# A change to a kernel

A Trainium2 kernel in raw Bass. Each change is traced through the code before it is run; then its result is given, and at the end why.

## The inputs

From the reference program:

~~~python
kernel_name = 'mk_conv_seq_d1_conv_nhwc192_r2_188ace'
~~~

The reference program's inputs, by name, type and shape:

~~~text
x: float32 [8, 64, 64, 96]
L0_conv_u_w: float32 [288, 96]
L0_conv_u_b: float32 [288]
L0_conv_v_w: float32 [288, 96]
L0_conv_v_b: float32 [288]
L0_conv_o_w: float32 [96, 288]
L0_conv_o_b: float32 [96]
L0_conv_rpe1_pos_w: float32 [256, 1]
L0_conv_rpe1_pos_b: float32 [256]
L0_conv_rpe1_lw: float32 [3, 256, 256]
L0_conv_rpe1_lb: float32 [3, 256]
L0_conv_rpe1_out_w: float32 [288, 256]
L0_conv_rpe1_out_b: float32 [288]
L0_conv_rpe2_pos_w: float32 [256, 1]
L0_conv_rpe2_pos_b: float32 [256]
L0_conv_rpe2_lw: float32 [3, 256, 256]
L0_conv_rpe2_lb: float32 [3, 256]
L0_conv_rpe2_out_w: float32 [288, 256]
L0_conv_rpe2_out_b: float32 [288]
~~~

## The kernel

This version passes the check below. Parts that the changes do not touch are left out, as marked.

~~~python
import itertools
import concourse.bass as bass
from concourse import mybir
from contextlib import ExitStack
IMAGES, HEIGHT, WIDTH, E = 8, 64, 64, 96
D = 288
RPE, LAYERS = 256, 3
EPS = 1e-8
P = 128
H = P // 2
NB = 4
STEPS = HEIGHT // 2
HALVES = IMAGES // NB
ALL_STEPS = HALVES * STEPS
KE = E + 1
NCH = D // E
UNIT = 8
UNITS = D // UNIT
RC = RPE // P
TOK = NB * P
CH = 4
CHUNKS = STEPS // CH
PAIRS = 4
STAGES = 3
EARLY = 256
ROOT_GUESS = 0x1FBD1DF5
def tno_kernel(nc, x, x_eT, u_wT, u_b, v_wT, v_b, o_wT, o_b, pos_w, pos_b, lwT, lb, out_wT, out_b, out):
    f32, f32r, i32 = mybir.dt.float32, mybir.dt.float32r, mybir.dt.int32
    ALU, ACT, AX = mybir.AluOpType, mybir.ActivationFunctionType, mybir.AxisListType
    ctx = ExitStack()
    with ctx:
        base = -(-nc.sbuf_base // 32) * 32
        def place(name, shape, offset, dtype=f32):
            return nc.alloc_sbuf_tensor_at(name, shape, dtype, offset=base + offset)
        V_BYTES = STEPS * D * NB * 4
        v = place("v", [P, STEPS * NB, D], 0)
        w_raw = place("w_raw", [KE, 2, D], 0)
        x_all = place("x_all", [P, STEPS, NB, E], V_BYTES - STEPS * NB * E * 4)
        R0 = 79104
        r_lw = place("r_lw", [P, 2, LAYERS, RC, RPE], R0)
        r_ow = place("r_ow", [P, 2, RC, D], R0 + 12288)
        r_ob = place("r_ob", [1, 2, D], R0 + 16896)
        V = V_BYTES
        U_BYTES = D * NB * 4
        u_in = place("u_in", [P, CH, NB, D], V)
        x_e = place("x_e", [E, 2, TOK], V + 18432)
        x_e1 = place("x_e1", [E, CH, TOK], V + 18432)
        XHL = [22528, 28160]
        xh = [place(f"xh{k}", [KE, TOK], V + XHL[k], f32r) for k in range(2)]
        xl = [place(f"xl{k}", [KE, TOK], V + XHL[k] + 2048, f32r) for k in range(2)]
        xa = [place(f"xa{k}", [P, NB, E], V + (26624, 49152)[k]) for k in range(2)]
        u_out = place("u_out", [P, NB, D], V + 32256)
        g = place("g", [KE, 2, NCH, TOK], V + 36864, f32r)
        g1 = [place(f"g1{k}", [KE, 2, NCH, TOK], V + 26624 + 12288 * k, f32r) for k in range(2)]
        x_n = place("x_n", [P, CH * NB, E], V + 18432)
        stage = [place(f"stage{k}", [P, 2, H, UNIT], V + U_BYTES * (2, 3, 1)[k]) for k in range(STAGES)]
        toepA = [place(f"toepA{k}", [P, UNIT, P], V + (50688, 40960)[k]) for k in range(2)]
        toepB = [place(f"toepB{k}", [P, UNIT, P], V + (28160, 32256)[k]) for k in range(2)]
        vt = [place(f"vt{k}", [P, UNIT, P], V + (36864, 45056)[k]) for k in range(2)]
        r_h = place("r_h", [P, 2, RC, P], V + 36864)
        r_sq = place("r_sq", [P, 2, RC, P], V + 38912)
        r_in = place("r_in", [P, 2, RC, P], V + 40960)
        x_sq = place("x_sq", [P, CH * NB, E], V + 43008)
        r_a = place("r_a", [P, 2, D], V + 50688)
        r_diag = place("r_diag", [P, 2, P], V + 52992)
        r_pos = place("r_pos", [P, P], V + 54016)
        r_ones = place("r_ones", [P, P], V + 54528)
        r_posi = place("r_posi", [P, P], V + 55040, i32)
        wo_raw = place("wo_raw", [KE, NCH, E], V + 55552)
        r_pw = place("r_pw", [P, 2, 2, RC], V + 32256)
        r_lb = place("r_lb", [P, 2, LAYERS, RC], V + 32288)
        K = V + 56704
        wv = place("wv", [KE, 2, D], K, f32r)
        wu = place("wu", [KE, 2, D], K + 2304, f32r)
        wo = place("wo", [KE, 2, NCH, E], K + 4608, f32r)
        ident = place("ident", [P, P], K + 6912)
        rn = place("rn", [P, ALL_STEPS * NB], K + 7424)
        n_tmp = place("n_tmp", [P, 3, CH * NB + 2], K + 8448)
        assert base + K + 8672 <= nc.sbuf_usable_end
        ps = ctx.enter_context(nc.psum_tensor("ps", [P, 8, 512], f32))
        X_BANK, O_BANK, Y_BANK = 6, 7, 4
        VT_BANK = 4
        SET_BANK = [0, 2]
        u_dram = nc.dram_tensor("u_dram", (HALVES, STEPS, P, D * NB), f32, kind="Internal").ap()
        a_dram = nc.dram_tensor("a_dram", (2, UNITS, P, UNIT), f32, kind="Internal").ap()
        def sem(name):
            return ctx.enter_context(nc.semaphore(name))
        x_all_loaded = sem("x_all_loaded")
        weights_loaded, wo_loaded, wo_split = sem("weights_loaded"), sem("wo_loaded"), sem("wo_split")
        w_split = sem("w_split")
        pos_loaded, rpe_loaded = sem("pos_loaded"), sem("rpe_loaded")
        zeroed, consts_ready, positions = sem("zeroed"), sem("consts_ready"), sem("positions")
# ... lines 93 to 96 left out
        xn_loaded, squared, norms_summed, norms_ready = (
            sem("xn_loaded"), sem("squared"), sem("norms_summed"), sem("norms_ready"))
# ... lines 99 to 101 left out
        projected, silu_done = sem("projected"), sem("silu_done")
        rows_set, g_rows_set = sem("rows_set"), sem("g_rows_set")
        ua_stored = [sem(f"ua_stored{k}") for k in range(2)]
        ub_stored = sem("ub_stored")
        u_loaded = [sem(f"u_loaded{k}") for k in range(CH)]
        ug_part, ug_ready, y_transposed = sem("ug_part"), sem("ug_ready"), sem("y_transposed")
        gh_ready, gl_ready = sem("gh_ready"), sem("gl_ready")
        o_projected, o_ready = sem("o_projected"), sem("o_ready")
        xe_loaded = [[sem(f"xe_loaded{h}{k}") for k in range((2, CH)[h])] for h in range(2)]
        o_stored = [[sem(f"o_stored{h}{k}") for k in range((2, CH)[h])] for h in range(2)]
        stage_loaded = [sem(f"stage_loaded{k}") for k in range(STAGES)]
        toepA_ready, toepB_ready = sem("toepA_ready"), sem("toepB_ready")
        vt_transposed, vt_ready = sem("vt_transposed"), sem("vt_ready")
        toep_zeroed = sem("toep_zeroed")
        columns_done, conv_done, conv_out = sem("columns_done"), sem("conv_done"), sem("conv_out")
        def wait(engine, semaphore, count):
            if isinstance(count, int) and count <= 0:
                return
            engine.wait_ge(semaphore, count)
        def chunks(engine, body, alone=1, after=None, tail=2):
            for c in range(alone):
                body(c, c == 0, False)
            if after:
                after()
            with engine.Fori(alone, CHUNKS - tail) as c:
                body(c, False, False)
            for c in range(CHUNKS - tail, CHUNKS):
                body(c, False, c == CHUNKS - 1)
        def conv_through(engine, half, unit):
            engine.wait_ge(conv_out, UNITS * half + unit + 1)
        block = ctx.enter_context(nc.Block())
        @block.sync
        def _(sp):
            def rows_of(half, step, steps, i):
                j, first = step // (STEPS // 2), STEPS * half + 2 * (step % (STEPS // 2))
                return x[first:first + 2 * steps].rearrange("s (q c) (j i e) -> j i c (s q) e", q=2, j=2, i=2)[j, i]
            def tokens_of(array, half, step):
                j, first = step // (STEPS // 2), STEPS * half + 2 * (step % (STEPS // 2))
                return array[first:first + 2].rearrange("s e (j m) -> j e s m", j=2)[j]
            def load_x_all(c):
                wait(sp, x_all_loaded, 32 * c)
                for i in range(2):
                    sp.dma_start(x_all[H * i:H * i + H, CH * c:CH * (c + 1)].rearrange("p s n e -> p (s n) e"),
                                 rows_of(0, CH * c, CH, i)).then_inc(x_all_loaded, 16)
            load_x_all(0)
            sp.dma_start(r_pw[:, 0], pos_w).then_inc(pos_loaded, 16)
            sp.dma_start(r_pw[:, 1], pos_b).then_inc(pos_loaded, 16)
            sp.dma_start(w_raw[0:E, 0], v_wT).then_inc(weights_loaded, 16)
            sp.dma_start(w_raw[E:KE, 0], v_b).then_inc(weights_loaded, 16)
            sp.dma_start(w_raw[0:E, 1], u_wT).then_inc(weights_loaded, 16)
            sp.dma_start(w_raw[E:KE, 1], u_b).then_inc(weights_loaded, 16)
            load_x_all(1)
            sp.dma_start(r_lb[:], lb).then_inc(rpe_loaded, 16)
            for n in range(2):
                sp.dma_start(r_lw[:, n], lwT[n].rearrange("l (c p) o -> p l c o", p=P)).then_inc(rpe_loaded, 16)
# ... lines 157 to 161 left out
            def store_a():
                sp.wait_ge(a_ready, 2)
                for n in range(2):
                    sp.dma_start(a_dram[n].rearrange("u k c -> k u c"),
                                 r_a[:, n].rearrange("p (u c) -> p u c", c=UNIT)).then_inc(a_stored, 16)
            def load_norms(j):
                sp.wait_ge(norms_summed, CHUNKS + j)
                for i in range(2):
                    sp.dma_start(x_n[H * i:H * i + H], rows_of(1, CH * j, CH, i)).then_inc(xn_loaded, 16)
            def load_xa(t, r):
                for i in range(2):
                    sp.dma_start(xa[r % 2][H * i:H * i + H], rows_of(1, t, 1, i)).then_inc(xa_loaded[r % 2], 16)
            def load_u(half, t, r):
                sp.dma_start(u_in[:, r % CH].rearrange("p n c -> p (n c)"),
                             u_dram[half, bass.ds(t, 1)].rearrange("s p m -> p (s m)")).then_inc(u_loaded[r % CH], 16)
            def store_u(half, t, source, stored):
                sp.wait_ge(silu_done, PAIRS * (STEPS * half + t) + PAIRS)
                sp.dma_start(u_dram[half, bass.ds(t, 1)].rearrange("s p m -> p (s m)"),
                             source.rearrange("p n c -> p (n c)")).then_inc(stored, 16)
            def load_xe(half, t, r):
                k = r % (2, CH)[half]
                sp.dma_start((x_e, x_e1)[half][:, k].rearrange("e (s m) -> e s m", s=2), tokens_of(x_eT, half, t)
                             ).then_inc(xe_loaded[half][k], 16)
            def store_out(half, t, r):
                k = r % (2, CH)[half]
                sp.wait_ge(o_ready, STEPS * half + t + 1)
                sp.dma_start(tokens_of(out, half, t), (x_e, x_e1)[half][:, k].rearrange("e (s m) -> e s m", s=2)
                             ).then_inc(o_stored[half][k], 16)
            def load_stage(half, n):
                k = n % STAGES
                if n >= STAGES:
                    sp.wait_ge(toepA_ready, 2 * (UNITS * half + n - STAGES + 1))
                    sp.wait_ge(toepB_ready, 2 * (UNITS * half + n - STAGES + 1))
                src = a_dram[0, n]
                runs = bass.AP(src.tensor, src.offset, [[UNIT, H], [UNITS * P * UNIT, 2], [1, H * UNIT]])
                for i in range(2):
                    sp.dma_start(stage[k][H * i:H * i + H].rearrange("p a k c -> p a (k c)"), runs
                                 ).then_inc(stage_loaded[k], 16)
            def after_networks():
                store_a()
                sp.wait_ge(a_stored, 32)
                load_stage(0, 0)
                load_stage(0, 1)
            def phase_a(c, first, last):
                if c + 3 < CHUNKS:
                    load_x_all(c + 3)
                for r in range(CH):
                    store_u(0, CH * c + r, u_in[:, r % 2], ua_stored[r % 2])
            for c in range(CHUNKS):
                if c == LAYERS + 1:
                    after_networks()
                phase_a(c, c == 0, c == CHUNKS - 1)
            def phase_c(half):
                if half == 0:
                    sp.wait_ge(ua_stored[1], 16 * (STEPS // 2))
                    load_norms(0)
                load_stage(half, 2)
                for n in range(STAGES, UNITS):
                    load_stage(half, n)
                    if half == 0 and n % 4 == 2 and n // 4 < CHUNKS:
                        load_norms(n // 4)
                    if n == 24:
                        if half == 0:
                            sp.wait_ge(ua_stored[0], 16 * (STEPS // 2))
                            load_xa(0, 0)
                            load_xa(1, 1)
                        else:
                            sp.wait_ge(ub_stored, 16 * STEPS)
                        load_u(half, 0, 0)
                if half:
                    for k in range(2):
                        sp.wait_ge(o_stored[0][k], 16 * (STEPS // 2))
                else:
                    sp.wait_ge(norms_summed, 2 * CHUNKS)
                for k in range((2, CH)[half]):
                    load_xe(half, k, k)
                for k in (2, 3, 1):
                    n = UNITS - STAGES + (2, 3, 1).index(k)
                    sp.wait_ge(toepA_ready, 2 * (UNITS * half + n + 1))
                    sp.wait_ge(toepB_ready, 2 * (UNITS * half + n + 1))
                    load_u(half, k, k)
            def phase_b0():
                sp.wait_ge(x_transposed, STEPS + 1)
                load_xa(2, 2)
                def body(c, first, last):
                    for r in range(CH):
                        t = CH * c + r
                        if not (first and r == 0) and not (last and r > 0):
                            sp.wait_ge(y_transposed, NCH * t)
                            load_u(0, t + 3, r + 3)
                        if t + 3 < STEPS:
                            sp.wait_ge(x_transposed, STEPS + t + 2)
                            load_xa(t + 3, r + 1)
                        if not first or r >= 2:
                            sp.wait_ge(o_stored[0][r % 2], 32 * c + 16 * (r // 2))
                            load_xe(0, t, r)
                        if not (first and r == 0):
                            store_out(0, t - 1, r + 1)
                        if t == STEPS - 1:
                            for n in range(2):
                                sp.wait_ge(y_transposed, NCH * (t + n))
                                load_stage(1, n)
                        store_u(1, t, u_out, ub_stored)
                for c in range(CHUNKS):
                    body(c, c == 0, c == CHUNKS - 1)
                store_out(0, STEPS - 1, STEPS - 1)
            def phase_b1():
                def body(c, first, last):
                    for r in range(CH):
                        t = CH * c + r
                        if not (first and r == 0) and not (last and r > 0):
                            sp.wait_ge(y_transposed, NCH * STEPS + NCH * t)
                            load_u(1, t + 3, r + 3)
                        if not (first and r < CH - 1) and not (last and r == CH - 1):
                            up = (r + 1) // CH
                            sp.wait_ge(o_stored[1][(r + 1) % CH], 16 * c + 16 * up)
                            load_xe(1, t + 1, r + 1)
                        if not first or r >= 2:
                            store_out(1, t - 2, r + 2)
# ... lines 281 to 288 left out
            for k in range(2):
                sp.wait_ge(o_stored[0][k], 16 * (STEPS // 2))
            for k in range(CH):
                sp.wait_ge(o_stored[1][k], 16 * (STEPS // CH))
        @block.gpsimd
        def _(pool):
            nc.gpsimd.memset(ident[:], 0.0).then_inc(zeroed, 1)
            nc.gpsimd.memset(r_ones[:], 1.0).then_inc(zeroed, 1)
            pool.wait_ge(zeroed, 2)
            nc.gpsimd.affine_select(out=ident[:], in_=ident[:], compare_op=ALU.not_equal, fill=1.0, base=0,
                                    pattern=[[-1, P]], channel_multiplier=1).then_inc(consts_ready, 1)
            nc.gpsimd.iota(r_posi[:], pattern=[[-1, P]], base=WIDTH - 1, channel_multiplier=0).then_inc(positions, 1)
            pool.wait_ge(positions, 1)
            nc.gpsimd.tensor_copy(r_pos[:], r_posi[:]).then_inc(positions, 1)
            def scale(xs, source, r):
                factor = rn[:, bass.ds(xs * NB, NB)].unsqueeze(2).to_broadcast([P, NB, E])
                nc.gpsimd.tensor_tensor(out=xa[r % 2][:], in0=source, in1=factor, op=ALU.mult).then_inc(x_scaled, 1)
            def scale_a0(t, c, r):
                pool.wait_ge(norms_ready, c + 1)
                wait(pool, x_transposed, t - 1)
                scale(t, x_all[:, bass.ds(t, 1)].rearrange("p s n e -> p (s n) e"), r)
            def scale_a1(t, loads, chunk, r):
                pool.wait_ge(norms_ready, CHUNKS + chunk + 1)
                pool.wait_ge(xa_loaded[r % 2], 32 * loads)
                scale(STEPS + t, xa[r % 2][:], r)
            def square(source, target):
                nc.gpsimd.tensor_tensor(out=target, in0=source, in1=source, op=ALU.mult).then_inc(squared, 1)
            def square_a0(c, r):
                if r == 0:
                    pool.wait_ge(x_all_loaded, 32 * (c + 1))
                    wait(pool, norms_summed, c)
                square(x_all[:, bass.ds(CH * c + r, 1)].rearrange("p s n e -> p (s n) e"),
                       x_sq[:, NB * r:NB * (r + 1)])
            def square_a1(j):
                pool.wait_ge(xn_loaded, 32 * (j + 1))
                square(x_n[:], x_n[:])
            for r in range(2):
# ... lines 326 to 328 left out
            def phase_a(c, first, last):
                for r in range(CH):
                    scale_a0(CH * c + r, c, r)
                    if first and r == 0:
                        square_a0(1, CH - 2)
                        square_a0(1, CH - 1)
                    if not (isinstance(c, int) and c >= CHUNKS - 2):
                        for k in ((), (0,), (1,), (2, 3))[r]:
                            square_a0(c + 2, k)
            chunks(pool, phase_a)
            def zero(tile, count):
                for k in range(2):
                    nc.gpsimd.memset(tile[H * k:H * k + H, :, H - H * k:P - H * k], 0.0).then_inc(toep_zeroed, 1)
                    pool.wait_ge(toep_zeroed, count + k + 1)
            pool.wait_ge(a_stored, 32)
            zero(toepA[0], 0)
            pool.wait_ge(norms_summed, CHUNKS)
            pool.wait_ge(x_scaled, STEPS)
            zero(toepA[1], 2)
            zero(toepB[1], 4)
            pool.wait_ge(projected, PAIRS * STEPS)
            zero(toepB[0], 6)
            for j in range(CHUNKS):
                square_a1(j)
            for t in range(2):
                scale_a1(t, 1, 0, t)
            def gate(half, t, r, loads, start=0, end=D):
                pool.wait_ge(u_loaded[r % CH], 16 * CHUNKS * half + 16 * loads)
                tile = u_in[:, r % CH, :, start:end]
                return nc.gpsimd.tensor_tensor(
                    out=tile, in0=tile, in1=v[:, bass.ds(t * NB, NB), start:end], op=ALU.mult)
            def open_b(half):
                conv_through(pool, half, EARLY // UNIT - 1)
                gate(half, 0, 0, 1, 0, EARLY).then_inc(ug_part, 1)
                conv_through(pool, half, UNITS - 1)
                pool.wait_ge(ug_part, half + 1)
                gate(half, 0, 0, 1, EARLY, D).then_inc(ug_ready, 1)
            open_b(0)
            def body0(c, first, last):
                for r in range(CH):
                    t = CH * c + r
                    if not (last and r == CH - 1):
                        gate(0, t + 1, r + 1, c + 1 + (r + 1) // CH).then_inc(ug_ready, 1)
                    if not (last and r >= CH - 2):
                        scale_a1(t + 2, 2 * c + (r // 2 + 2), c + (r + 2) // CH, r)
            chunks(pool, body0)
            pool.wait_ge(projected, 2 * PAIRS * STEPS)
            zero(toepB[0], 8)
            pool.wait_ge(o_projected, STEPS)
            zero(toepA[1], 10)
            pool.wait_ge(ub_stored, 16 * STEPS)
            zero(toepB[1], 12)
            open_b(1)
            def body1(c, first, last):
                for r in range(CH):
                    if not (last and r == CH - 1):
                        gate(1, CH * c + (r + 1), r + 1, c + 1 + (r + 1) // CH).then_inc(ug_ready, 1)
            chunks(pool, body1)
        @block.scalar
        def _(act):
            def high_x(xs, r, bank=X_BANK):
                act.wait_ge(x_transposed, xs + 1)
                wait(act, projected, PAIRS * (xs - 1))
                nc.scalar.copy(xh[r % 2][0:E], ps[0:E, bank]).then_inc(xh_ready, 1)
            def silu(xs, pair, target):
                act.wait_ge(projected, PAIRS * xs + (pair + 1))
                b = 2 * (pair % 2)
                nc.scalar.activation(target, ps[:, b:b + 2, 0:D], ACT.Silu).then_inc(silu_done, 1)
            def silu_v(half, t, pair):
                if half:
                    act.wait_ge(ug_ready, t + 1)
                silu(STEPS * half + t, pair, v[:, bass.ds(t * NB + 2 * pair, 2)])
            def silu_u(half, t, pair, tile, stored, count):
                wait(act, stored, count)
                silu(STEPS * half + t, 2 + pair, tile[:, 2 * pair:2 * pair + 2])
            def high_g(m, k, bank, tile, free):
                act.wait_ge(y_transposed, NCH * m + (k + 1))
                wait(act, o_projected, free)
                nc.scalar.copy(tile[0:E, 0, k], ps[0:E, bank]).then_inc(gh_ready, 1)
            high_x(0, 0)
            def phase_a(c, first, last):
                for r in range(CH):
                    t = CH * c + r
                    if not (last and r == CH - 1):
                        high_x(t + 1, r + 1)
                    for pair in range(2):
                        silu_v(0, t, pair)
                    for pair in range(2):
                        silu_u(0, t, pair, u_in[:, r % 2], ua_stored[r % 2], 32 * c + 16 * (r // 2))
            chunks(act, phase_a)
            def phase_c(half):
                def evacuate_vt(n):
                    N = UNITS * half + n
                    act.wait_ge(vt_transposed, N + 1)
                    wait(act, conv_done, N - 1)
                    nc.scalar.copy(vt[n % 2][:], ps[:, VT_BANK:VT_BANK + 2].rearrange("p b (c m) -> p (b c) m", m=P)
                                   ).then_inc(vt_ready, 1)
                def evacuate_y(n):
                    act.wait_ge(conv_done, UNITS * half + n + 1)
                    bank = SET_BANK[n % 2]
                    nc.scalar.copy(v[:, :, UNIT * n:UNIT * n + UNIT],
                                   ps[:, bank:bank + 2].rearrange("p b (c m) -> p m (b c)", m=P)).then_inc(conv_out, 1)
                evacuate_vt(0)
                for n in range(UNITS):
                    if n + 1 < UNITS:
                        evacuate_vt(n + 1)
                    elif half == 0:
                        high_x(STEPS, 0)
                    evacuate_y(n)
# ... lines 438 to 457 left out
            def body1(c, first, last):
                for r in range(CH):
                    t = CH * c + r
                    for k in range(NCH):
                        high_g(STEPS + t, k, NCH * (r % 2) + k, g1[r % 2], 0 if first and r < 2 else STEPS + t - 1)
# ... lines 463 to 467 left out
        def _(dve):
            links = [0]
            def link(instruction):
                links[0] += 1
                instruction.then_inc(dve_chain, 1)
                dve.wait_ge(dve_chain, links[0])
            def inverse(total, root, inv):
                ts, stt = nc.vector.tensor_scalar, nc.vector.scalar_tensor_tensor
                steps = [lambda: ts(root.bitcast(i32), total.bitcast(i32), 1, None, ALU.logical_shift_right),
                         lambda: ts(root.bitcast(i32), root.bitcast(i32), float(ROOT_GUESS), None, ALU.add)]
                for _ in range(3):
                    steps += [lambda: nc.vector.reciprocal(inv, root),
                              lambda: stt(out=inv, in0=inv, scalar=0.5, in1=total, op0=ALU.mult, op1=ALU.mult),
                              lambda: stt(out=root, in0=root, scalar=0.5, in1=inv, op0=ALU.mult, op1=ALU.add)]
                return steps + [lambda: ts(root, root, EPS, None, ALU.add)]
            def set_x_rows(k):
                nc.vector.memset(xh[k][E:KE].bitcast(f32), 1.0).then_inc(rows_set, 1)
                nc.vector.memset(xl[k][E:KE].bitcast(f32), 0.0).then_inc(rows_set, 1)
            for k in range(2):
                set_x_rows(k)
            dve.wait_ge(x_all_loaded, 32)
            for r in (2, 3):
                nc.vector.tensor_tensor(out=x_sq[:, NB * r:NB * (r + 1)], in0=x_all[:, r], in1=x_all[:, r],
                                        op=ALU.mult).then_inc(squared, 1)
            dve.wait_ge(pos_loaded, 2 * 16)
            dve.wait_ge(positions, 2)
            for n in range(2):
                for c in range(RC):
# ... lines 496 to 498 left out
            def norms(first_step, steps, batch, layer=None):
# ... lines 500 to 506 left out
                def piece(k):
                    if k == 0:
                        dve.wait_ge(norms_summed, batch + 1)
                        if layer is not None:
                            dve.wait_ge(rpe_summed, layer + 1)
# ... lines 512 to 521 left out
            def sum_squares(steps, x2, batch, squares):
                dve.wait_ge(squared, squares)
                nc.vector.reduce_sum(n_tmp[:, 0, 0:steps * NB], x2, axis=AX.X).then_inc(norms_summed, 1)
            def sum_a0(c):
                sum_squares(CH, x_sq[:], c, CH * (c + 1))
            def sum_a1(j):
                sum_squares(CH, x_n[:], CHUNKS + j, CH * CHUNKS + j + 1)
            def norms_a0(c, layer=None):
                return norms(CH * c, CH, c, layer)
            def norms_a1(j):
                return norms(STEPS + CH * j, CH, CHUNKS + j)
            def run(pieces):
                for piece in pieces:
                    piece()
            def rpe_square():
                nc.vector.tensor_tensor(out=r_sq[:], in0=r_h[:], in1=r_h[:], op=ALU.mult).then_inc(rpe_squared, 1)
            def rpe_norm(layer):
                dve.wait_ge(rpe_spread, layer + 1)
                for c in range(RC):
                    nc.vector.scalar_tensor_tensor(out=r_in[:, :, c], in0=r_h[:, :, c], scalar=0.0,
                                                   in1=ps[:, 4, 0:2 * P].rearrange("p (n k) -> p n k", n=2),
                                                   op0=ALU.max, op1=ALU.mult).then_inc(rpe_normed, 1)
            def rpe_finish(layer):
                if layer == 0:
                    dve.wait_ge(rpe_loaded, 7 * 16)
                dve.wait_ge(rpe_layer, layer + 1)
                for n in range(2):
                    if layer == LAYERS:
# ... lines 550 to 558 left out
            def low_x(xs, r, bank=X_BANK):
                dve.wait_ge(xh_ready, xs + 1)
                nc.vector.tensor_tensor(out=xl[r % 2][0:E], in0=ps[0:E, bank], in1=xh[r % 2][0:E].bitcast(f32),
                                        op=ALU.subtract).then_inc(xl_ready, 1)
            sum_a0(0)
            run(norms_a0(0))
            rpe_square()
            dve.wait_ge(weights_loaded, 4 * 16)
            for n, w in enumerate((wv, wu)):
                nc.vector.tensor_copy(w[:, 0], w_raw[:, n]).then_inc(w_split, 1)
                dve.wait_ge(w_split, 2 * n + 1)
                nc.vector.tensor_tensor(out=w[:, 1], in0=w_raw[:, n], in1=w[:, 0].bitcast(f32), op=ALU.subtract
                                        ).then_inc(w_split, 1)
            low_x(0, 0)
            def phase_a(c, first, last):
                networks = isinstance(c, int) and c <= LAYERS
                for r in range(CH):
                    if not (last and r == CH - 1):
                        low_x(CH * c + (r + 1), r + 1)
                    if r == 0 and not last:
                        pieces = norms_a0(c + 1, c if networks else None)
                    if r < 2 and not last:
                        half_way = len(pieces) // 2
                        run(pieces[half_way * r:half_way * (r + 1)])
                    if networks and r == 2:
                        rpe_norm(c)
                    if networks and r == 3:
                        rpe_finish(c)
                    if r == 3 and not (isinstance(c, int) and c >= CHUNKS - 2):
                        sum_a0(c + 2)
            sum_a0(1)
            chunks(dve, phase_a, LAYERS + 1)
            dve.wait_ge(wo_loaded, 2 * 16)
            for n, (w, raw) in enumerate(((wo[0:E], wo_raw[0:E]), (wo[E:KE, :, 0:1], wo_raw[E:KE, 0:1]))):
                nc.vector.tensor_copy(w[:, 0], raw).then_inc(wo_split, 1)
                dve.wait_ge(wo_split, 2 * n + 1)
                nc.vector.tensor_tensor(out=w[:, 1], in0=raw, in1=w[:, 0].bitcast(f32), op=ALU.subtract).then_inc(wo_split, 1)
            def phase_c(half):
                def toeplitz(axis, n):
                    N = UNITS * half + n
                    dve.wait_ge(stage_loaded[n % STAGES], 32 * ((UNITS // STAGES) * half + n // STAGES + 1))
                    for k in range(2):
                        rows = slice(H * k, H * k + H)
                        nc.vector.tensor_copy(
                            (toepA, toepB)[axis][n % 2][rows, :, rows],
                            stage[n % STAGES][rows, axis].rearrange("p k c -> p c k")[:, :, ::-1]
                        ).then_inc((toepA_ready, toepB_ready)[axis], 1)
                toeplitz(0, 0)
                if half:
                    add_x(0, STEPS - 1, STEPS - 1, 16 * (STEPS // 2))
                dve.wait_ge(projected, PAIRS * STEPS * (half + 1))
                toeplitz(1, 0)
                if half:
                    dve.wait_ge(o_projected, STEPS)
                toeplitz(0, 1)
                if half:
                    dve.wait_ge(ub_stored, 16 * STEPS)
                toeplitz(1, 1)
                for n in range(UNITS):
                    if n + 2 < UNITS:
                        dve.wait_ge(columns_done, UNITS * half + n + 1)
                        toeplitz(0, n + 2)
                    if half == 0 and n % 4 == 0 and n // 4 < CHUNKS:
                        sum_a1(n // 4)
                        pieces = iter(norms_a1(n // 4))
                    if half == 0:
                        run(itertools.islice(pieces, 4))
                    if n + 2 < UNITS:
                        dve.wait_ge(conv_done, UNITS * half + n + 1)
                        toeplitz(1, n + 2)
                if half == 0:
                    set_x_rows(0)
                    low_x(STEPS, 0)
            def set_rows(half, tiles):
                dve.wait_ge(conv_done, UNITS * (half + 1))
                for tile in tiles:
                    for k, value in enumerate((1.0, 0.0)):
                        nc.vector.memset(tile[E:KE, k, 0].bitcast(f32), value).then_inc(g_rows_set, 1)
            def low_g(m, k, bank, tile):
                dve.wait_ge(gh_ready, NCH * m + (k + 1))
                nc.vector.tensor_tensor(out=tile[0:E, 1, k], in0=ps[0:E, bank], in1=tile[0:E, 0, k].bitcast(f32),
                                        op=ALU.subtract).then_inc(gl_ready, 1)
            def add_x(half, t, r, loads):
                k = r % (2, CH)[half]
                tile = (x_e, x_e1)[half][:, k]
                dve.wait_ge(xe_loaded[half][k], loads)
                dve.wait_ge(o_projected, STEPS * half + t + 1)
                bank = O_BANK if half == 0 else 6 + r % 2
                nc.vector.tensor_tensor(out=tile, in0=ps[0:E, bank], in1=tile, op=ALU.add).then_inc(o_ready, 1)
# ... lines 648 to 661 left out
            def body1(c, first, last):
                for r in range(CH):
                    t = CH * c + r
                    if not first or r >= 2:
                        add_x(1, t - 2, r + 2, 16 * c + (16 if r >= 2 else 0))
                    for k in range(NCH):
                        low_g(STEPS + t, k, NCH * (r % 2) + k, g1[r % 2])
# ... lines 669 to 678 left out
        def _(pe):
            def rpe_part(layer, r):
# ... lines 681 to 696 left out
                elif r == 3:
                    pe.wait_ge(rpe_normed, RC * (layer + 1))
                    for n in range(2):
                        if layer < LAYERS:
# ... lines 701 to 711 left out
            SPLIT = ((0, 0), (1, 0), (0, 1))
            def transpose_x(xs, r, bank=X_BANK):
                pe.wait_ge(x_scaled, xs + 1)
                wait(pe, xl_ready, xs)
                for n in range(NB):
                    last = nc.tensor.transpose(ps[0:E, bank, n * P:(n + 1) * P], xa[r % 2][:, n], ident[:])
                last.then_inc(x_transposed, 1)
            def project(xs, r, pair):
                pe.wait_ge(xl_ready, xs + 1)
                wait(pe, silu_done, PAIRS * xs + (pair - 1))
                w = (wv, wu)[pair // 2]
                for n in range(2 * (pair % 2), 2 * (pair % 2) + 2):
                    for k, (xp, wp) in enumerate(SPLIT):
                        last = nc.tensor.matmul(ps[:, n, 0:D], (xh, xl)[xp][r % 2][:, n * P:(n + 1) * P],
                                                w[:, wp], start=(k == 0), stop=(k == len(SPLIT) - 1))
                last.then_inc(projected, 1)
            def transpose_g(half, t, r, k, bank, free):
                m = STEPS * half + t
                pe.wait_ge(ug_ready, m + 1)
                wait(pe, gl_ready, free)
                columns = ps[0:E, bank].rearrange("p (s i q c) -> p s q i c", s=2, i=2, q=2)
                for n in range(NB):
                    last = nc.tensor.transpose(columns[:, n // 2, n % 2], u_in[:, r % CH, n, k * E:(k + 1) * E], ident[:])
                last.then_inc(y_transposed, 1)
            def project_out(m, tile, bank, free, which=range(NCH)):
                for k in which:
                    if k == 0:
                        wait(pe, o_ready, free)
                    pe.wait_ge(gl_ready, NCH * m + (k + 1))
                    rows = KE if k == 0 else E
                    for s, (gp, wp) in enumerate(SPLIT):
                        last = nc.tensor.matmul(ps[0:E, bank], wo[0:rows, wp, k], tile[0:rows, gp, k],
                                                start=(k + s == 0), stop=(k == NCH - 1 and s == len(SPLIT) - 1))
                    if k == NCH - 1:
                        last.then_inc(o_projected, 1)
# ... lines 747 to 750 left out
            def phase_a(c, first, last):
                for r in range(CH):
                    t = CH * c + r
                    if not (last and r == CH - 1):
                        transpose_x(t + 1, r + 1)
                    if isinstance(c, int) and c <= LAYERS:
                        rpe_part(c, r)
                    for pair in range(PAIRS):
                        project(t, r, pair)
            chunks(pe, phase_a, LAYERS + 1)
            def phase_c(half):
                def transpose_v(n):
                    N = UNITS * half + n
                    wait(pe, vt_ready, N)
                    for c in range(UNIT):
                        last = nc.tensor.transpose(ps[:, VT_BANK + c // NB, (c % NB) * P:(c % NB + 1) * P],
                                                   v[:, :, UNIT * n + c], ident[:])
                    last.then_inc(vt_transposed, 1)
                def zeroed_for(n):
                    return ((2, 8), (4, 6)) if half == 0 else ((2, 10), (12, 14))
                def along_columns(n):
                    N = UNITS * half + n
                    if n < 2:
                        pe.wait_ge(toep_zeroed, zeroed_for(n)[n][0])
                    pe.wait_ge(toepA_ready, 2 * (N + 1))
                    if n >= 2:
                        conv_through(pe, half, n - 2)
                    for c in range(UNIT):
                        last = nc.tensor.matmul(ps[:, SET_BANK[n % 2] + c // NB, (c % NB) * P:(c % NB + 1) * P],
                                                toepA[n % 2][:, c], v[:, :, UNIT * n + c],
                                                start=(c % NB == 0), stop=False, skip_group_check=True)
                    last.then_inc(columns_done, 1)
                def along_rows(n):
                    N = UNITS * half + n
                    if n < 2:
                        pe.wait_ge(toep_zeroed, zeroed_for(n)[n][1])
                    pe.wait_ge(vt_ready, N + 1)
                    pe.wait_ge(toepB_ready, 2 * (N + 1))
                    for c in range(UNIT):
                        last = nc.tensor.matmul(ps[:, SET_BANK[n % 2] + c // NB, (c % NB) * P:(c % NB + 1) * P],
                                                vt[n % 2][:, c], toepB[n % 2][:, c],
                                                start=False, stop=True, skip_group_check=True)
                    last.then_inc(conv_done, 1)
                pe.wait_ge(silu_done, PAIRS * STEPS * (half + 1) - 2)
                transpose_v(0)
                for n in range(UNITS):
                    if n < 2:
                        pe.wait_ge(silu_done, PAIRS * STEPS * (half + 1) - 1 + n)
                    along_columns(n)
                    if n + 1 < UNITS:
                        transpose_v(n + 1)
                    elif half == 0:
                        transpose_x(STEPS, 0)
                    along_rows(n)
# ... lines 805 to 833 left out
            def body1(c, first, last):
                for r in range(CH):
                    t = CH * c + r
                    if first and r == 0:
                        conv_through(pe, 1, UNITS - 1)
                    for k in range(NCH):
                        transpose_g(1, t, r, k, NCH * (r % 2) + k, 0 if first and r < 2 else NCH * (STEPS - 2) + NCH * t + (k + 1))
                    if first and r == 1:
                        pe.wait_ge(g_rows_set, 6)
                    if not (first and r == 0):
                        project_out(STEPS + t - 1, g1[(r + 1) % 2], 6 + (r + 1) % 2, 0 if first and r < 3 else STEPS + t - 2)
# ... lines 845 to 849 left out
def kernel(**inputs):
# ... lines 851 to 870 left out
    for name, a in arrays.items():
        a = _np.ascontiguousarray(a)
        ins[f"in_{name}"] = a
        args.append(nc.dram_tensor(f"in_{name}", a.shape, _mybir.dt.from_np(a.dtype), kind="ExternalInput").ap())
    args.append(nc.dram_tensor("out_0", (ALL_STEPS, E, TOK), _mybir.dt.float32, kind="ExternalOutput").ap())
# ... lines 876 to 880 left out
~~~

## The check

Each version is built for the chip and then run in the instruction-level simulator with its race detector on. The run must end, and the outputs must be finite and agree with the reference within bounds. A version can fail by a data race, a semaphore race, a deadlock, NaN or inf, wrong values, a read of memory that it has not written, or a refusal by the build. The simulator fills memory that was never written with NaN and refuses most reads of bytes that still belong to an earlier tile.

## Change 1, to the kernel above

~~~diff
--- before.py
+++ after.py
@@ -45,17 +45,18 @@
         u_in = place("u_in", [P, CH, NB, D], V)
         x_e = place("x_e", [E, 2, TOK], V + 18432)
         x_e1 = place("x_e1", [E, CH, TOK], V + 18432)
-        XHL = [22528, 28160]
+        XHL = [22528, 32768]
         xh = [place(f"xh{k}", [KE, TOK], V + XHL[k], f32r) for k in range(2)]
         xl = [place(f"xl{k}", [KE, TOK], V + XHL[k] + 2048, f32r) for k in range(2)]
         xa = [place(f"xa{k}", [P, NB, E], V + (26624, 49152)[k]) for k in range(2)]
-        u_out = place("u_out", [P, NB, D], V + 32256)
+        u_out = place("u_out", [P, NB, D], V + 28160)
         g = place("g", [KE, 2, NCH, TOK], V + 36864, f32r)
         g1 = [place(f"g1{k}", [KE, 2, NCH, TOK], V + 26624 + 12288 * k, f32r) for k in range(2)]
-        x_n = place("x_n", [P, CH * NB, E], V + 18432)
-        stage = [place(f"stage{k}", [P, 2, H, UNIT], V + U_BYTES * (2, 3, 1)[k]) for k in range(STAGES)]
+        x_n = place("x_n", [P, CH * NB, E], V + 22528)
+        stage = [place(f"stage{k}", [P, 2, H, UNIT], V + U_BYTES * k) for k in range(STAGES)]
         toepA = [place(f"toepA{k}", [P, UNIT, P], V + (50688, 40960)[k]) for k in range(2)]
-        toepB = [place(f"toepB{k}", [P, UNIT, P], V + (28160, 32256)[k]) for k in range(2)]
+        toepB = [place(f"toepB{k}", [P, UNIT, P], V + (32768, 28672)[k]) for k in range(2)]
+        vc = [place(f"vc{k}", [P, UNIT, P], V + (13824, 18432)[k]) for k in range(2)]
         vt = [place(f"vt{k}", [P, UNIT, P], V + (36864, 45056)[k]) for k in range(2)]
         r_h = place("r_h", [P, 2, RC, P], V + 36864)
         r_sq = place("r_sq", [P, 2, RC, P], V + 38912)
@@ -67,8 +68,8 @@
         r_ones = place("r_ones", [P, P], V + 54528)
         r_posi = place("r_posi", [P, P], V + 55040, i32)
         wo_raw = place("wo_raw", [KE, NCH, E], V + 55552)
-        r_pw = place("r_pw", [P, 2, 2, RC], V + 32256)
-        r_lb = place("r_lb", [P, 2, LAYERS, RC], V + 32288)
+        r_pw = place("r_pw", [P, 2, 2, RC], V + 18432)
+        r_lb = place("r_lb", [P, 2, LAYERS, RC], V + 18464)
         K = V + 56704
         wv = place("wv", [KE, 2, D], K, f32r)
         wu = place("wu", [KE, 2, D], K + 2304, f32r)
@@ -77,6 +78,8 @@
         rn = place("rn", [P, ALL_STEPS * NB], K + 7424)
         n_tmp = place("n_tmp", [P, 3, CH * NB + 2], K + 8448)
         assert base + K + 8672 <= nc.sbuf_usable_end
+        def u_tile(half, r):
+            return u_out if half or r % 2 else u_in[:, 2]
         ps = ctx.enter_context(nc.psum_tensor("ps", [P, 8, 512], f32))
         X_BANK, O_BANK, Y_BANK = 6, 7, 4
         VT_BANK = 4
@@ -111,7 +114,7 @@
         o_stored = [[sem(f"o_stored{h}{k}") for k in range((2, CH)[h])] for h in range(2)]
         stage_loaded = [sem(f"stage_loaded{k}") for k in range(STAGES)]
         toepA_ready, toepB_ready = sem("toepA_ready"), sem("toepB_ready")
-        vt_transposed, vt_ready = sem("vt_transposed"), sem("vt_ready")
+        vc_ready, vt_transposed, vt_ready = sem("vc_ready"), sem("vt_transposed"), sem("vt_ready")
         toep_zeroed = sem("toep_zeroed")
         columns_done, conv_done, conv_out = sem("columns_done"), sem("conv_done"), sem("conv_out")
         def wait(engine, semaphore, count):
@@ -200,46 +203,45 @@
             def after_networks():
                 store_a()
                 sp.wait_ge(a_stored, 32)
-                load_stage(0, 0)
-                load_stage(0, 1)
+                for n in range(2):
+                    load_stage(0, n)
             def phase_a(c, first, last):
                 if c + 3 < CHUNKS:
                     load_x_all(c + 3)
                 for r in range(CH):
-                    store_u(0, CH * c + r, u_in[:, r % 2], ua_stored[r % 2])
+                    store_u(0, CH * c + r, u_tile(0, r), ua_stored[r % 2])
             for c in range(CHUNKS):
                 if c == LAYERS + 1:
                     after_networks()
                 phase_a(c, c == 0, c == CHUNKS - 1)
             def phase_c(half):
                 if half == 0:
-                    sp.wait_ge(ua_stored[1], 16 * (STEPS // 2))
+                    sp.wait_ge(ua_stored[0], 16 * (STEPS // 2))
                     load_norms(0)
-                load_stage(half, 2)
+                    load_stage(0, 2)
                 for n in range(STAGES, UNITS):
                     load_stage(half, n)
                     if half == 0 and n % 4 == 2 and n // 4 < CHUNKS:
                         load_norms(n // 4)
-                    if n == 24:
-                        if half == 0:
-                            sp.wait_ge(ua_stored[0], 16 * (STEPS // 2))
-                            load_xa(0, 0)
-                            load_xa(1, 1)
+                if half == 0:
+                    sp.wait_ge(norms_summed, 2 * CHUNKS)
+                    load_xa(0, 0)
+                    load_xa(1, 1)
+                for k in range(STAGES):
+                    n = UNITS - STAGES + k
+                    sp.wait_ge(toepA_ready, 2 * (UNITS * half + n + 1))
+                    sp.wait_ge(toepB_ready, 2 * (UNITS * half + n + 1))
+                    if k == 0:
+                        if half:
+                            sp.wait_ge(ub_stored, 16 * STEPS)
                         else:
-                            sp.wait_ge(ub_stored, 16 * STEPS)
-                        load_u(half, 0, 0)
-                if half:
-                    for k in range(2):
-                        sp.wait_ge(o_stored[0][k], 16 * (STEPS // 2))
-                else:
-                    sp.wait_ge(norms_summed, 2 * CHUNKS)
+                            sp.wait_ge(ua_stored[1], 16 * (STEPS // 2))
+                    load_u(half, k, k)
+                sp.wait_ge(columns_done, UNITS * half + UNITS - 1)
+                load_u(half, 3, 3)
+                sp.wait_ge(columns_done, UNITS * half + UNITS)
                 for k in range((2, CH)[half]):
                     load_xe(half, k, k)
-                for k in (2, 3, 1):
-                    n = UNITS - STAGES + (2, 3, 1).index(k)
-                    sp.wait_ge(toepA_ready, 2 * (UNITS * half + n + 1))
-                    sp.wait_ge(toepB_ready, 2 * (UNITS * half + n + 1))
-                    load_u(half, k, k)
             def phase_b0():
                 sp.wait_ge(x_transposed, STEPS + 1)
                 load_xa(2, 2)
@@ -258,8 +260,8 @@
                         if not (first and r == 0):
                             store_out(0, t - 1, r + 1)
                         if t == STEPS - 1:
-                            for n in range(2):
-                                sp.wait_ge(y_transposed, NCH * (t + n))
+                            sp.wait_ge(y_transposed, NCH * t)
+                            for n in range(STAGES):
                                 load_stage(1, n)
                         store_u(1, t, u_out, ub_stored)
                 for c in range(CHUNKS):
@@ -340,16 +342,34 @@
                 for k in range(2):
                     nc.gpsimd.memset(tile[H * k:H * k + H, :, H - H * k:P - H * k], 0.0).then_inc(toep_zeroed, 1)
                     pool.wait_ge(toep_zeroed, count + k + 1)
+            def by_channels(half, n):
+                if n == 0:
+                    pool.wait_ge(silu_done, PAIRS * STEPS * (half + 1) - 2)
+                if n < 2 and half:
+                    if n == 0:
+                        pool.wait_ge(y_transposed, NCH * STEPS)
+                    else:
+                        for k in range(2):
+                            pool.wait_ge(o_stored[0][k], 16 * (STEPS // 2))
+                if n >= 2:
+                    pool.wait_ge(columns_done, UNITS * half + n - 1)
+                nc.gpsimd.tensor_copy(vc[n % 2][:], v[:, :, UNIT * n:UNIT * n + UNIT].rearrange("p m c -> p c m")
+                     ).then_inc(vc_ready, 1)
             pool.wait_ge(a_stored, 32)
             zero(toepA[0], 0)
             pool.wait_ge(norms_summed, CHUNKS)
             pool.wait_ge(x_scaled, STEPS)
             zero(toepA[1], 2)
-            zero(toepB[1], 4)
+            by_channels(0, 0)
             pool.wait_ge(projected, PAIRS * STEPS)
-            zero(toepB[0], 6)
-            for j in range(CHUNKS):
-                square_a1(j)
+            zero(toepB[0], 4)
+            by_channels(0, 1)
+            pool.wait_ge(ua_stored[1], 16 * (STEPS // 2))
+            zero(toepB[1], 6)
+            for n in range(2, UNITS):
+                by_channels(0, n)
+                if n % 4 == 2 and n // 4 < CHUNKS:
+                    square_a1(n // 4)
             for t in range(2):
                 scale_a1(t, 1, 0, t)
             def gate(half, t, r, loads, start=0, end=D):
@@ -374,10 +394,13 @@
             chunks(pool, body0)
             pool.wait_ge(projected, 2 * PAIRS * STEPS)
             zero(toepB[0], 8)
+            by_channels(1, 0)
             pool.wait_ge(o_projected, STEPS)
             zero(toepA[1], 10)
             pool.wait_ge(ub_stored, 16 * STEPS)
             zero(toepB[1], 12)
+            for n in range(1, UNITS):
+                by_channels(1, n)
             open_b(1)
             def body1(c, first, last):
                 for r in range(CH):
@@ -414,7 +437,7 @@
                     for pair in range(2):
                         silu_v(0, t, pair)
                     for pair in range(2):
-                        silu_u(0, t, pair, u_in[:, r % 2], ua_stored[r % 2], 32 * c + 16 * (r // 2))
+                        silu_u(0, t, pair, u_tile(0, r), ua_stored[r % 2], 16 * (2 * c + r // 2) if isinstance(c, int) else 32 * c + 16 * (r // 2))
             chunks(act, phase_a)
             def phase_c(half):
                 def evacuate_vt(n):
@@ -613,6 +636,8 @@
                 toeplitz(0, 1)
                 if half:
                     dve.wait_ge(ub_stored, 16 * STEPS)
+                else:
+                    dve.wait_ge(ua_stored[1], 16 * (STEPS // 2))
                 toeplitz(1, 1)
                 for n in range(UNITS):
                     if n + 2 < UNITS:
@@ -767,17 +792,18 @@
                                                    v[:, :, UNIT * n + c], ident[:])
                     last.then_inc(vt_transposed, 1)
                 def zeroed_for(n):
-                    return ((2, 8), (4, 6)) if half == 0 else ((2, 10), (12, 14))
+                    return ((2, 6), (4, 8)) if half == 0 else ((2, 10), (12, 14))
                 def along_columns(n):
                     N = UNITS * half + n
                     if n < 2:
                         pe.wait_ge(toep_zeroed, zeroed_for(n)[n][0])
                     pe.wait_ge(toepA_ready, 2 * (N + 1))
+                    pe.wait_ge(vc_ready, N + 1)
                     if n >= 2:
                         conv_through(pe, half, n - 2)
                     for c in range(UNIT):
                         last = nc.tensor.matmul(ps[:, SET_BANK[n % 2] + c // NB, (c % NB) * P:(c % NB + 1) * P],
-                                                toepA[n % 2][:, c], v[:, :, UNIT * n + c],
+                                                toepA[n % 2][:, c], vc[n % 2][:, c],
                                                 start=(c % NB == 0), stop=False, skip_group_check=True)
                     last.then_inc(columns_done, 1)
                 def along_rows(n):
~~~

### Trace

1. Hunks in diff order, offsets in bytes from V.
- Placement: xh1/xl1 move to 32768-36864, u_out to 28160-32768, x_n to 22528-28672. The stages move to 0, 4608 and 9216 (4096 each). toepB0 becomes 32768-36864 and toepB1 28672-32768. New vc0 is 13824-17920 and vc1 18432-22528.
- r_pw and r_lb move to 18432-18512.
- New `u_tile`: u_out for odd r, `u_in[:, 2]` for even r in half 0.
- New semaphore vc_ready.
- sync: after_networks becomes a loop, phase_a stores from u_tile, and phase_c(0) opens on ua_stored[0] instead of ua_stored[1]. The u, xa and xe loads move to the end of phase_c, and phase_b0 preloads three stages.
- gpsimd: new `by_channels`, zero order changed to toepB0 then toepB1, and the squares spread over the units.
- scalar: silu_u writes u_tile.
- vector: half 0 waits ua_stored[1] before `toeplitz(1, 1)`.
- tensor: zeroed_for counts, a vc_ready wait, and vc as the moving operand.

2. Constants: STEPS=32, CHUNKS=8, PAIRS=4, UNITS=36. A u tile is 4*288*4 = 4608 bytes. x_n is 16*96*4 = 6144 bytes, so it ends at 28672. No end of the arena moved, so the space assertion is unaffected.

3. r_pw/r_lb at 18432: who else writes there in half 0? Only vc1, through `by_channels(0, 1)`, after `pool.wait_ge(a_stored, 32)`; a_stored follows the finished networks, which are the readers. Closed.

4. Phase A u tiles. Step 0 goes to u_in slot 2 (9216-13824), step 1 to u_out, step 2 waits for ua_stored[0]>=16, step 31 (c=7, r=3) waits for ua_stored[1] >= 16*(14+1) = 240, that is, 15 odd stores. The integer and register forms of the count agree. stage0 and stage1 load at chunk 4 into slots 0 and 1, clear of slot 2. Closed.

5. stage2 (9216-13312) overlaps the even tile. Its load follows `sp.wait_ge(ua_stored[0], 16 * (STEPS // 2))`, 256, all sixteen even stores. Closed for stage2.

6. `load_norms(0)` sits behind that same wait. Its removed companion was the ua_stored[1] wait. What does x_n cover now? 22528-28672: of the tiles that phase A uses, xh0, xl0, xa0 (26624-28160) and the first 512 bytes of u_out (28160-28672). xh0, xl0 and xa0: sync has passed silu_done>=128 in store_u for step 31, so every projection and transpose of phase A is finished. Those three close.

7. u_out: step 31's store is issued by `sp.dma_start(u_dram..., source...).then_inc(stored, 16)` with source u_out. It reads 28160-32768 on all 128 partitions and completes on ua_stored[1], taking it from 240 to 256. Next on sync: ua_stored[0]>=256 (the step 30 store and earlier), then `sp.wait_ge(norms_summed, CHUNKS + j)` = 8, met by vector's eight phase A sums, then DMAs into x_n. Does any of these imply ua_stored[1]=256? The norms_summed increments up to 8 come from sum_a0, which has no dependence on that store. The first sync wait for ua_stored[1] is later, at k == 0 after the whole stage loop. The waits of gpsimd and vector on ua_stored[1] do not hold sync back before load_norms(0).

8. Could the same queue order them? The store has 128 partitions; each x_n load has 64 partitions (H=64), so their shares over the sixteen DMA engines differ. The Trainium skill's DMA page says nothing orders DMAs across the 16 engines, and that the completion semaphore is the ordering available. Even the guarantee that an earlier descriptor has finished reading is per queue of one engine. The x_n write to 28160-28672 is therefore unordered with the store's read of those bytes. The bytes are real on both sides: x_n's last 512 bytes are loaded, and u_out's first 512 bytes are stored.

9. Does the race depend on timing? The absence of an ordering edge does not: the step 31 store is always the last one issued, and load_norms(0) always follows without its semaphore.

10. Remaining places. by_channels(0,0) waits silu_done>=126: step 31's v pairs are numbers 125 and 126, so v is complete. For n>=2 it waits columns_done>=n-1, meaning unit n-2 has read that vc slot. evacuate_y(n) overwrites v's unit n only after conv_done n+1, which follows vc_ready n+1. Closed.

11. Deadlock question over the squares: pool at n=4j+2 waits xn_loaded 32(j+1). Sync issues load_norms(j) after load_stage(4j+2), which needs toep ready for unit 4j-1, and norms_summed 8+j from sum_a1(j-1) at unit 4j-4. Vector in iteration 4j waits for squared; pool reaches it once columns_done>=4j+1, which needs toepA of unit 4j (built in iteration 4j-2) and toepB of 4j-1 (iteration 4j-3). For j=1: pool at n=6, columns 4 needs A4 and rows 3 needs B3, both made before iteration 4 sums. j=7 is n=30, below 36. No cycle.

12. Zero counts: A0 gives 2, A1 4, B0 6, B1 8; rows 0 waits 6, rows 1 waits 8. toepB0 over xh1/xl1 waits projected>=128. toepB1 (28672-32768) over u_out waits ua_stored[1]>=256 on both pool and vector. These waits show the hazard covered for toepB1 and not for x_n.

13. End of phase_c(0): xa loads follow norms_summed>=16, so x_n is dead. Slots 0-2 follow toeps 33, 34 and 35. Slot 3 follows columns_done>=35 (unit 34, vc0), and xe follows 36 (vc1). Half 1: vc0 waits y_transposed>=96, vc1 waits o_stored of both slots. phase_b0 preloads stages 0-2 at y_transposed>=93, when step 30 (slot 2) has been read. Consistent. The rest of body0 and phase_b1 is left out and no conclusion rests on it.

14. Operands: gpsimd copies SBUF to SBUF and never touches PSUM, and vc is f32 with the same [P,128] columns as before. Legal.

15. Ranking: the one fault found is the unordered pair in steps 7-8, which comes before any later phase and exists on every schedule. Nothing in the printed lines points to a hang or a refusal. Forecast: the race detector reports u_out's step 31 store against the first x_n load.

Verdict before the run: it fails with a data race (chance of passing: 7 in 100).

### Result

The version failed with a data race.

~~~text
RaceCondition: Single-core race (core 0)
WRITE(x_n_68) without proper synchronization with prior op READ(u_out_64) that updates ua_stored1 to 256, but this WRITE only waited on ua_stored1 >= 240. Both are SDMA packets (numbered per (queue, engine) ring, over the whole run, in the order their producers registered them): prior is packets on HWDGE queue of SP (qSPDynamicHW) engines 0,1,2,3,4,5,6,7,8,9,10,11,12,13,14,15 (#68 on engine 0); current is packets on HWDGE queue of SP (qSPDynamicHW) engines 0,1,2,3,4,5,6,7,8,9,10,11,12,13,14,15 (#69 on engine 0): the two DMAs spray these bytes over their engines differently (or the simulator do [cut]
Prior Instruction I-210 :  SP DMACopy wait:S[silu_done]>=128 out=[dt.float32@u_dram_set+4571136:[[1152, 128], [1, 1152]]] in=[dt.float32@u_out_64_set:[[1152, 128], [1, 1152]]] queue=qSPDynamicHW mode=Copy oob_is_err=True cce_op=AluOpType.bypass single_packet=False ant_dge_precooked=True  update:S[ua_stored1]+=16
Current Instruction I-213 :  SP DMACopy wait:S[norms_summed]>=8 out=[dt.float32@x_n_68_set:[[1536, 64], [96, 16], [1, 96]]] in=[dt.float32@in_x_set+1572864:[[384, 64], [24576, 16], [1, 96]]] queue=qSPDynamicHW mode=Copy oob_is_err=True cce_op=AluOpType.bypass single_packet=False ant_dge_precooked=False  update:S[xn_loaded]+=16
~~~

## Trying a fix

Steps 7 and 8 found this fault: I-210 is step 31's u_out store raising ua_stored1 to 256; I-213 is `load_norms(0)` writing x_n after only 240 was established. The repair must add the 256 wait before `load_norms(0)`; the message is cut near its end.

~~~diff
--- before.py
+++ after.py
@@ -218,4 +218,5 @@
                 if half == 0:
                     sp.wait_ge(ua_stored[0], 16 * (STEPS // 2))
+                    sp.wait_ge(ua_stored[1], 16 * (STEPS // 2))
                     load_norms(0)
                     load_stage(0, 2)
~~~

Sixteen odd stores raise ua_stored[1] to exactly 256, so both x_n loads now follow the last read of u_out. All those stores are already issued, so the wait cannot deadlock; it takes no space and changes no count. The later wait at k == 0 becomes redundant but harmless. The risk left is a second fault hidden so far, most likely in the left-out rows of phase B or at the half boundary, where the printed waits appear complete. Chance of passing: 86 in 100.

The patched version passed the check.

The run confirms that the added wait cures the detected race and that no other fault appears in the check; the patched version was not run on a chip. It gives up the overlap of the last odd store with `load_stage(0, 2)`, which needed only the even stores. The forecast's "the last read of u_out" is true of phase A only: `store_u(1, t, u_out, ub_stored)` reads it again later. For the left-out lines of phase B the run alone speaks.

## Why change 1 failed

The deciding rule, in both the message and the Trainium skill's DMA page, is that one queue does not order two DMAs spread differently over the 16 engines. Before the change `x_n` lay at V+18432, clear of the u tiles in `u_in` slots 0 and 1, and SP waited for all odd stores first. By that page a chip could also store x data as part of u for step 31, which would be real harm; not run.

The trace in hindsight. The forecast made before the run was right. Steps 7 and 8 decided it and hold.

Step 3 has one false claim: of the bytes at 18432 it says "Only vc1". `x_e` is placed at V + 18432 too, and `load_xe` writes it in half 0. Those loads follow `columns_done` >= 36 in `phase_c(0)`, so the closure survives. Step 3 also takes the network readers as finished, though `rpe_part` and `rpe_finish` are partly left out.

The pass agrees with the zero counts of step 12 and the stage preloads of step 13. It also bears out step 11: the patched version keeps the squares, their sums and the `x_n` loads at the same units, and it ran to the end.

To carry over. When a change moves SBUF buffers or changes the waits before a DMA load, list the byte overlaps. For every earlier DMA that reads or writes those bytes, look for its full completion count, awaited directly or through another wait. The queue alone orders only an earlier read before a later write, and only where the packets that touch the same bytes share one queue of one engine.
